# A change to a kernel

A Trainium2 kernel in raw Bass. Each change is traced through the code before it is run; then its result is given, and at the end why.

## The inputs

From the reference program:

~~~python
kernel_name = 'mk_flamingo_gated_d1_seqx_r2_4460f4'
~~~

The reference program's inputs, by name, type and shape:

~~~text
x: float32 [4, 1024, 512]
ctx_1024: float32 [4, 1024, 512]
g_xattn: float32 [1]
g_ffn: float32 [1]
L0_ffn_w_gate: float32 [1536, 512]
L0_ffn_w_up: float32 [1536, 512]
L0_ffn_w_down: float32 [512, 1536]
~~~

## The kernel

This version passes the check below. Parts that the changes do not touch are left out, as marked.

~~~python
from contextlib import ExitStack
import concourse.bass as bass
import numpy as np
from concourse import mybir
ALU = mybir.AluOpType
ACT = mybir.ActivationFunctionType
AX = mybir.AxisListType
F32 = mybir.dt.float32
F32R = mybir.dt.float32r
F16 = mybir.dt.float16
I16 = mybir.dt.int16
U16 = mybir.dt.uint16
RMAX = bass.bass_isa.ReduceOp.max
B, T, H, NH, HD, I = 4, 1024, 512, 16, 32, 1536
N = B * T
NT = N // 128
OT = I // 128
CC = H // 128
NCH = N // 512
MAGIC = 12582912.0
QMAX = 32767.0
SCALE = float(np.float32(1.0) / np.sqrt(np.float32(HD)))
# ... lines 23 to 70 stand in the diff
        self.hf, self.s = hf, s = g // 8, g % 8
        self.p, self.qc = p, qc = hf // 2, hf % 2
        w = 8 * qc + s
        self.inside = 0 <= hf < NHALF
        m = g + 8 + LEAD
        self.hm, self.im = m // 8, m % 8
        self.maxima = 0 <= self.hm < NHALF
        self.out = hf - 1 if s == 3 and 1 <= hf <= NHALF else None
        self.turn = None
        if w == 8 and 0 <= p and p + 2 < NQ:
            self.turn = (p + 2, 0)
        elif w == 0 and 0 <= p and p + 1 < NQ:
# ... lines 83 to 89 stand in the diff
            k = (0, 2, 6, 8, 10, 14).index(w)
            self.rope = (p + 2, k // 3, k % 3)
        elif -10 <= g <= -5:
            self.rope = (1, (g + 10) // 3, (g + 10) % 3)
        self.add = hf - 1 if s == 4 and 1 <= hf < NHALF else None
        self.norm = []
        if w >= 8 and 2 <= p + 3 < NQ:
# ... lines 97 to 114 left out
        if w >= 13 and 0 <= p < NQ:
            self.stats = (p, 0, w - 13)
        elif 5 <= w < 8 and 1 <= p <= NQ:
            self.stats = (p - 1, 1, w - 5)
        self.ln2 = []
# ... lines 120 to 134 stand in the diff
                if i + 1 + j < len(steps):
# ... lines 136 to 141 stand in the diff
        if st.maxima:
            uses += [("max", st.hm, 2 * st.im), ("max", st.hm, 2 * st.im + 1)]
        if st.out is not None:
            uses.append(("out", st.out))
        if st.turn is not None:
            uses.append(("turn", *st.turn))
        uses += [j for j in st.side if j[0] == "wturn"]
# ... lines 149 to 159 left out
def w_no(m, k):
    return 12 * m + k + 1
class Arena:
    def __init__(self, nc):
        self.nc, self.at, self.end = nc, (nc.sbuf_base + 63) // 64 * 64, nc.sbuf_usable_end // 64 * 64
# ... lines 165 to 170 left out
class Kernel:
    def __init__(self, nc, ctx, x, ctx_in, gx, gf, wg, wu, wd, cos_d, sin_d, id_d, bias_d, out):
# ... lines 173 to 183 left out
        self.wt_d = [[nc.dram_tensor(f"wt{m}{j}_scratch", (128, OT, H), F16).ap() for j in range(2)] for m in range(3)]
        self.quad = quad = [ctx.enter_context(nc.psum_tensor(f"quad{i}", [128, 1024], F32)) for i in range(4)]
        self.score = [quad[2][:, 0:512], quad[2][:, 512:1024]]
        self.num, self.den = quad[3][:, 0:512], quad[3][:, 512:1024]
        A = Arena(nc)
        self.ident = A("ident", [128, 128], F32)
# ... lines 190 to 202 left out
        self.wmx = A("wmx", [128, 12], F32)
# ... lines 204 to 212 left out
        self.QA = [A(f"QA{i}", [128, 2 * T], F32R) for i in range(4)]
        self.KA = [A(f"KA{i}", [128, 2 * T], F32R) for i in range(4)]
        self.Pb = [A(f"P{i}", [128, 4, 512], F32) for i in range(NP)]
        self.Ps = [A(f"Ps{i}", [128, 4, 512], F32) for i in range(2)]
# ... lines 217 to 222 stand in the diff
        self.st1 = [A(f"st1{i}", [128, 6], F32) for i in range(2)]
        self.st2 = A("st2", [128, 8, 4, 6], F32)
        self.rmx = A("rmx", [128, 8, 4], F32)
        self.rmn = A("rmn", [128, 8, 4], F32)
        self.ya = [A(f"ya{i}", [128, 8], F32) for i in range(4)]
        self.wsc = A("wsc", [128, 12 * 16], F32)
        self.wrc = A("wrc", [128, 12 * 16], F32)
# ... lines 230 to 236 stand in the diff
        self.xn = A("xn", [128, 8, 128], F32)
        self.t1 = [A(f"t1{i}", [128, 8, 128], F32) for i in range(2)]
        self.t2 = A("t2", [128, 8, 128], F32)
        self.hi = [A(f"hi{i}", [128, T], F32R) for i in range(2)]
        self.lo = [A(f"lo{i}", [128, T], F32R) for i in range(2)]
        gq_at = A.end - 2 * OT * N
        self.gq = nc.alloc_sbuf_tensor_at("gq", [128, OT, N], I16, offset=gq_at)
        A.at = early
        self.Wg = [A(f"Wg{i}", [128, OT, H], F16) for i in range(2)]
        self.xf = [A(f"xf{i}", [128, H], F32) for i in range(NXF)]
        A.at = start
# ... lines 248 to 259 left out
        A.at = gt_at
        self.Wd = [A(f"Wd{i}", [128, OT, H], F16) for i in range(2)]
        assert A.at <= gq_at
        A.at = start
        self.uf = [A(f"uf{i}", [128, GW], F32) for i in range(NUF)]
        self.uq = [A(f"uq{i}", [128, GW], I16) for i in range(NUQ)]
        self.oh = [A(f"oh{i}", [128, OT, 512], F16) for i in range(2)]
        self.ol = [A(f"ol{i}", [128, OT, 512], F16) for i in range(2)]
# ... lines 268 to 273 stand in the diff
            return ctx.enter_context(nc.semaphore(name))
        self.d_id, self.d_g, self.d_cs, self.d_bias = sem("d_id"), sem("d_g"), sem("d_cs"), sem("d_bias")
        self.d_cg = [sem(f"d_cg{i}") for i in range(3)]
        self.d_xg = [sem(f"d_xg{i}") for i in range(4)]
        self.d_xl = [sem(f"d_xl{i}") for i in range(NXL)]
        self.d_st = [sem(f"d_st{i}") for i in range(8)]
        self.d_crow = [sem(f"d_crow{i}") for i in range(2)]
        self.d_x2s = sem("d_x2s")
        self.d_wl = [sem(f"d_wl{i}") for i in range(NWL)]
        self.d_wh = [[sem(f"d_wh{i}{j}") for j in range(2)] for i in range(2)]
# ... lines 284 to 293 left out
        self.pe_tden, self.pe_tnum, self.pe_wturn = sem("pe_tden"), sem("pe_tnum"), sem("pe_wturn")
# ... lines 295 to 297 left out
        self.a_num, self.a_den, self.a_wh = sem("a_num"), sem("a_den"), sem("a_wh")
# ... lines 299 to 302 left out
        self.v_rope0, self.v_lo, self.v_max, self.v_cm, self.v_row = sem("v_rope0"), sem("v_lo"), sem("v_max"), sem("v_cm"), sem("v_row")
        self.v_rec, self.v_x2, self.v_x2b = sem("v_rec"), sem("v_x2"), sem("v_x2b")
        self.v_sum, self.v_st2, self.v_mv2, self.v_r2 = sem("v_sum"), sem("v_st2"), sem("v_mv2"), sem("v_r2")
        self.v_wmax, self.v_wsc, self.v_wmul, self.v_wrnd = sem("v_wmax"), sem("v_wsc"), sem("v_wmul"), sem("v_wrnd")
        self.v_wl, self.v_xc, self.v_xq, self.v_xlo = sem("v_wl"), sem("v_xc"), sem("v_xq"), sem("v_xlo")
        self.v_mx, self.v_sgq, self.v_gab, self.v_gmax = sem("v_mx"), sem("v_sgq"), sem("v_gab"), sem("v_gmax")
        self.v_g2, self.v_q, self.v_pab, self.v_pmax = sem("v_g2"), sem("v_q"), sem("v_pab"), sem("v_pmax")
# ... lines 310 to 313 left out
        self.g_wq, self.g_wall, self.g_red = sem("g_wq"), sem("g_wall"), sem("g_red")
    def bank(self, use, half):
        return self.quad[UNIT[use] % 2][:, 512 * half:512 * half + 512]
    def bank_release(self, use, half):
        n = UNIT[use] - 2
        while n >= 0:
# ... lines 320 to 324 left out
            if kind == "turn":
                return self.v_lo, turn_no(*a, half)
            if half == 0:
# ... lines 328 to 333 stand in the diff
        return self.w_in[2][128 * (k // 3):128 * (k // 3) + 128, 512 * (k % 3):512 * (k % 3) + 512]
# ... lines 335 to 338 left out
QS = {n: k for k, n in enumerate(
# ... lines 340 to 349 left out
    for step in range(1, 49):
# ... lines 351 to 365 left out
def sync_program(e, K):
# ... lines 367 to 380 left out
    def stack(p, h):
# ... lines 382 to 398 left out
        for i in range(2):
            b = 16 * i + 4 * (p % 4) + h
            e.dma_start(K.KA[k][96 + i:97 + i, c].bitcast(F32), K.biasr[b:b + 1, :].bitcast(F32)).then_inc(sem, 16)
    def write_rows(hf):
        p, qc, k = hf // 2, hf % 2, hf % 2
# ... lines 404 to 421 stand in the diff
                dst, src = K.wt_d[m][i][:, n, :], K.wh[n % 2][i][:, :]
            else:
                ct, pc = n // 3, n % 3
                dst = K.wt_d[m][i][:, 4 * pc:4 * pc + 4, 128 * ct:128 * ct + 128]
                src = K.wh[n % 2][i][:, :].rearrange("p (a n) -> p a n", a=4)
            if i == 0:
                e.wait_ge(K.a_wh, w_no(m, n))
            else:
                e.wait_ge(K.v_wl, w_no(m, n))
            e.dma_start(dst, src).then_inc(K.d_wh[n % 2][i], 16)
# ... lines 432 to 456 left out
    for st in STEPS:
# ... lines 458 to 473 left out
        if st.ffn_loads:
            for h in range(2):
                for i in range(2):
                    e.wait_ge(K.d_wh[h][i], 16 * 6)
# ... lines 478 to 483 left out
        for job in st.side:
            if job[0] == "load":
# ... lines 486 to 493 stand in the diff
        k = (12 * cp + ot) if dst_d is K.gate_d else 48 + 4 * ot + cp
        e.wait_ge(K.a_ev, k + 1)
        e.dma_start(dst_d[ot, :, 1024 * cp:1024 * cp + 1024], K.ev[k % NEV][:, :]).then_inc(K.d_ev[k % NEV], 16)
    def load_wu(ot):
        if ot == 0:
            e.wait_ge(K.pe_prj, 36)
# ... lines 500 to 506 stand in the diff
            e.dma_start(K.Wu[ot % 2][i][:, 0, :], K.wt_d[1][i][:, ot, :]).then_inc(K.d_Wu[ot % 2], 16)
    for n in range(NXF):
# ... lines 509 to 514 stand in the diff
            if cp < 3 and ot < 8:
                load_x(8 * cp + 8 + ot)
    def load_gate(n):
        cp, ot = n % 4, n // 4
        k = 12 * cp + ot
# ... lines 520 to 525 left out
    for ot in range(OT):
        if ot + 1 < OT:
            load_wu(ot + 1)
        for cp in range(4):
            store_projection((ot, cp), K.up_d)
            for n in GATE_PLAN[4 * ot + cp]:
                if n + 2 < 48:
# ... lines 533 to 538 stand in the diff
        n = uf_uses[0]
# ... lines 540 to 549 left out
        ch, ot = TODO[n]
# ... lines 551 to 586 left out
def tensor_program(e, K):
    ident = K.ident[:, :]
    def turn(p, w):
        use = ("turn", p, w)
        for half in range(2):
# ... lines 592 to 598 left out
            for i in range(4):
                mm = e.transpose(K.bank(use, half)[:, 128 * i:128 * i + 128], K.t1[w][:, 4 * half + i, :], ident)
            mm.then_inc(K.pe_turn, 1)
    def row_max(hm, u):
        p, qc, h, qt = hm // 2, hm % 2, u // 4, u % 4
# ... lines 604 to 606 left out
        use = ("max", hm, u)
        if qc == 0 and u % 4 == 0:
            e.wait_ge(K.d_st[2 * k + a], 128 * (p // 2) + 128)
        for c in range(2):
            if c == 0 or K.bank_release(use, 1) != K.bank_release(use, 0):
                e.wait_ge(*K.bank_release(use, c))
            mm = e.matmul(K.bank(use, c), K.QA[k][0:98, q0:q0 + 128], K.KA[k][0:98, a * T + 512 * c:a * T + 512 * c + 512],
                          start=True, stop=True)
        mm.then_inc(K.pe_max, 1)
    def score(hf, kt, h):
        p, qc, j, a = hf // 2, hf % 2, h // 2, h % 2
        k = 2 * (p % 2) + j
        n = score_no(hf, kt, h)
# ... lines 620 to 628 stand in the diff
    e.wait_ge(K.a_aux, 4)
    e.wait_ge(K.v_aux, 4)
    before = None
    for st in STEPS:
# ... lines 633 to 641 left out
        if before is not None and before.inside:
# ... lines 643 to 646 left out
            for h in range(4):
                mm = e.matmul(K.num[32 * h:32 * h + 32, :], K.cg[p % 3][:, kt, 32 * h:32 * h + 32],
                              K.Pb[before.g % NP][:, h, :], start=kt == 0, stop=kt == 7)
            mm.then_inc(K.pe_pv, 1)
        if st.out is not None:
            hf = st.out
            for half, src, sem, done in ((0, K.denT, K.a_den, K.pe_tden), (1, K.numT, K.a_num, K.pe_tnum)):
                ps = K.bank(("out", hf), half)
                e.wait_ge(*K.bank_release(("out", hf), half))
                e.wait_ge(sem, hf + 1)
                for i in range(4):
                    mm = e.transpose(ps[:, 128 * i:128 * i + 128], src[:, 128 * i:128 * i + 128], ident)
                mm.then_inc(done, 1)
        if st.turn is not None:
# ... lines 661 to 673 stand in the diff
                e.wait_ge(K.a_den, hf)
# ... lines 675 to 678 left out
            for h in range(4):
                mm = e.matmul(K.den[32 * h:32 * h + 32, :], K.ones[:, :], K.Ps[n % 2][:, h, :], start=n == 0, stop=n == 3)
# ... lines 681 to 693 stand in the diff
        mm.then_inc(K.pe_tx, 1)
    def project(k, W, wslot, cp, nq, between):
        z = k % nq
        for h in range(2):
            c0 = 1024 * cp + 512 * h
# ... lines 699 to 706 left out
            for n, (w_, x_, c) in enumerate(terms):
                mm = e.matmul(K.quad[z][:, 512 * h:512 * h + 512], w_[:, wslot, 128 * c:128 * c + 128], x_[:, c, c0:c0 + 512],
                              start=n == 0, stop=n == 11)
        mm.then_inc(K.pe_prj, 1)
    for n in range(4):
        turn_x(n)
    e.wait_ge(K.d_Wg, 32)
# ... lines 714 to 721 stand in the diff
            project(48 + 4 * ot + cp, K.Wu[ot % 2], 0, cp, 4, ())
    for ch in range(NCH):
        k = ch % 2
        for i in range(4):
            n = 4 * ch + i
            z = n % 8
            ps = K.quad[z // 2][:, 512 * (z % 2):512 * (z % 2) + 512]
# ... lines 729 to 735 left out
            for ot in range(OT):
                if i == 0:
                    e.wait_ge(K.v_ol, OT * ch + ot + 1)
                for o, r in ((K.oh, 0), (K.ol, 0), (K.oh, 1)):
                    mm = e.matmul(ps, o[k][:, ot, sl], K.Wd[r][:, ot, :], start=m == 0, stop=m == 3 * OT - 1)
                    m += 1
            mm.then_inc(K.pe_down, 1)
def scalar_program(e, K):
# ... lines 744 to 761 left out
    def exponent(hf, kt, h):
# ... lines 763 to 765 left out
        if h == 0 and n >= NP:
            m = n - NP
            e.wait_ge(K.pe_pv, m + 1)
            if m // 2 < 4 * (NHALF - 1):
                e.wait_ge(K.g_sum, m // 2 + 1)
# ... lines 771 to 776 stand in the diff
    for i in range(4):
        e.activation(K.QA[i][96:128, :], K.half[96:128, 0:1].to_broadcast([32, 2 * T]), ACT.Copy, scale=0.0, bias=1.0).then_inc(K.a_aux, 1)
    e.wait_ge(K.d_bias, 16)
    e.activation(K.biasr[:, :], K.Pb[NP - 1][0:32, 0:2, :].rearrange("p a n -> p (a n)"), ACT.Copy).then_inc(K.a_bias, 1)
# ... lines 781 to 784 left out
    for st in STEPS:
# ... lines 786 to 793 left out
        if st.den_out is not None:
# ... lines 795 to 798 left out
            e.activation(K.denT[:, :], K.den, ACT.Copy).then_inc(K.a_den, 1)
# ... lines 800 to 802 left out
        if st.turn is not None:
            turned(*st.turn, 0)
# ... lines 805 to 820 stand in the diff
        if k >= NEV:
            e.wait_ge(K.v_mx, k - NEV + 1)
            e.wait_ge(K.d_ev[k % NEV], 16 * (k // NEV))
        e.activation(K.ev[k % NEV][:, :], K.quad[k % nq][:, :], ACT.Copy).then_inc(K.a_ev, 1)
    e.wait_ge(K.d_x2s, 16 * NQ)
    for n in range(4):
        high_x(n)
    for cp in range(4):
        for ot in range(OT):
            if cp == ot == 0:
# ... lines 831 to 838 stand in the diff
    def sigmoid(n, i):
# ... lines 840 to 843 left out
        e.activation(K.sgm[n % NSG][:, :], view(n), ACT.Sigmoid, scale=sg).then_inc(K.a_sig, 1)
    e.wait_ge(K.v_q, Q_NO["g_r"])
    for ot in range(OT):
        for cp in range(4):
# ... lines 848 to 860 left out
    first, beside = g2_tail()
# ... lines 862 to 887 left out
        ch, ot = TODO[n]
# ... lines 889 to 897 left out
def vector_program(e, K):
    def row_stats(m):
        e.wait_ge(K.d_xl[m % NXL], 16 * (m // NXL) + 16)
        e.bn_stats(K.st1[m % 2][:, :], K.xl[m % NXL][:, :]).then_inc(K.v_st1, 1)
        e.wait_ge(K.v_st1, m + 1)
        e.bn_aggr(K.mv1[:, m, :], K.st1[m % 2][:, :]).then_inc(K.v_mv1, 1)
# ... lines 904 to 916 left out
    def layer_norm(job):
        what, n = job
        if what == "stat":
            row_stats(n)
        elif what == "r0":
            deviation_0(K.nwt, K.mv1, n, K.v_mv1, 8 * n + 8, K.v_r1, 6 * n)
        elif what == "r1":
            deviation_1(K.nwt, n, K.g_pow1, K.v_r1, 6 * n)
        elif what == "r2":
            deviation_2(K.nwt, K.rs1, n, K.v_r1, 6 * n)
            e.wait_ge(K.v_r1, 6 * n + 5)
            c = slice(8 * n, 8 * n + 8)
            e.scalar_tensor_tensor(K.nm1[:, c], K.mv1[:, c, 0], -1.0, K.rs1[:, c], ALU.mult, ALU.mult).then_inc(K.v_r1, 1)
    def row_max(hm, u):
        cm = K.cm[hm % 2]
        e.wait_ge(K.pe_max, max_no(hm, u))
        if u == 0:
            if hm < 2:
                e.wait_ge(K.v_cm, hm + 1)
            else:
                e.wait_ge(K.v_row, hm - 1)
        e.tensor_reduce(cm[:, u:u + 1], K.quad[UNIT["max", hm, u] % 2][:, :], AX.X, ALU.max).then_inc(K.v_max, 1)
# ... lines 939 to 945 stand in the diff
        e.wait_ge(K.a_hi, turn_no(p, w, half))
        if p > 0 and w == 0 and half == 0:
            for h in range(4):
                e.wait_ge(K.d_st[4 * ((p - 1) % 2) + h], 128 * ((p - 1) // 2) + 128)
        e.tensor_tensor(K.lo[w][:, c], K.bank(("turn", p, w), half), K.hi[w][:, c], ALU.subtract).then_inc(K.v_lo, 1)
    def centre_x(n):
# ... lines 952 to 954 left out
        e.tensor_scalar(K.xf[n % NXF][:, :], K.xf[n % NXF][:, :], K.mv2[:, n, 0:1], K.rs2[:, n:n + 1], ALU.subtract, ALU.mult).then_inc(K.v_xc, 1)
    for i in range(4):
# ... lines 957 to 965 stand in the diff
    cb = K.cos[:, :, :].unsqueeze(2).to_broadcast([128, 8, 4, HD])
    sb = K.sin[:, :, :].unsqueeze(2).to_broadcast([128, 8, 4, HD])
    e.wait_ge(K.d_cs, 32)
    e.wait_ge(K.a_xn, 8)
    e.tensor_tensor(o1, v, cb, ALU.mult).then_inc(K.v_rope0, 1)
    e.wait_ge(K.g_rope, 1)
    e.tensor_tensor(o2[:, :, :, 0:16], v[:, :, :, 16:32], sb[:, :, :, 0:16], ALU.mult).then_inc(K.v_rope0, 1)
    e.tensor_tensor(o2[:, :, :, 16:32], v[:, :, :, 0:16], sb[:, :, :, 16:32], ALU.mult).then_inc(K.v_rope0, 1)
    e.wait_ge(K.v_rope0, 3)
    e.tensor_tensor(K.t1[0][:, :, :], K.t1[0][:, :, :], K.t2[:, :, :], ALU.add).then_inc(K.v_rope0, 1)
# ... lines 976 to 978 left out
    def weight_now(job):
        what, m = job[:2]
# ... lines 981 to 991 stand in the diff
            e.tensor_scalar(K.wsc[:, :], K.wsc[:, :], 1.0 / 7.0, 1e-12, ALU.mult, ALU.max).then_inc(K.v_wsc, 1)
            e.wait_ge(K.v_wsc, 6 * m + 1)
            e.reciprocal(K.wrc[:, :], K.wsc[:, :]).then_inc(K.v_wsc, 1)
            e.tensor_reduce(wm[:, 4 * m:4 * m + 1], K.wsc[:, :], AX.X, ALU.max).then_inc(K.v_wsc, 1)
        elif what == "wnorm":
            e.wait_ge(K.g_wall, m + 1)
            e.tensor_scalar(wm[:, 4 * m + 2:4 * m + 3], wm[:, 4 * m + 1:4 * m + 2], 1.0 / 256.0, None, ALU.mult).then_inc(K.v_wsc, 1)
            e.wait_ge(K.v_wsc, 6 * m + 4)
# ... lines 1000 to 1022 stand in the diff
        base = 9 * b
        if stage == "a":
            e.wait_ge(K.v_st2, stats_no(4 * b + 3))
            e.tensor_reduce(ya[0][:, :], K.rmx[:, :, :], AX.X, ALU.max).then_inc(K.v_mv2, 1)
            e.tensor_reduce(ya[1][:, :], K.rmn[:, :, :], AX.X, ALU.min).then_inc(K.v_mv2, 1)
# ... lines 1028 to 1043 left out
    for st in STEPS:
# ... lines 1045 to 1047 left out
        if st.out is not None:
            hf = st.out
            p, qc = hf // 2, hf % 2
# ... lines 1051 to 1061 left out
            e.tensor_tensor(y.rearrange("p i (h d) -> p i h d", d=HD), num, K.rdn[:, :, :].unsqueeze(3).to_broadcast([128, 4, 4, HD]),
                            ALU.mult).then_inc(K.v_x2, 1)
            if hf == NHALF - 1:
                e.wait_ge(K.v_x2, hf + 1)
                e.tensor_tensor(y, y, K.xg[p % 4][:, 4 * qc:4 * qc + 4, :], ALU.add).then_inc(K.v_x2b, 1)
        if st.turn is not None:
# ... lines 1068 to 1075 stand in the diff
            layer_norm_2(b, stage)
        if st.ffn_loads:
            for n in range(NXF):
                centre_x(n)
# ... lines 1080 to 1085 stand in the diff
            n = st.sum[1]
            e.wait_ge(K.a_exp, score_no(st.hf, st.s, 3))
            e.wait_ge(K.pe_den, 4 * st.hf + n - 1)
            e.tensor_tensor(K.Ps[n % 2][:, :, :], K.Pb[(st.g - 1) % NP][:, :, :], K.Pb[st.g % NP][:, :, :], ALU.add).then_inc(K.v_sum, 1)
        if st.stats is not None:
            p, qc, part = st.stats
# ... lines 1092 to 1104 left out
    sc = {n: K.scalar(k) for n, k in QS.items()}
# ... lines 1106 to 1111 left out
    def quant_scale(b, f, names, ops):
        v, s, r0, r = (sc[n] for n in names)
        e.tensor_scalar(v, b, f, 1.0 / QMAX, ALU.mult, ALU.mult).then_inc(K.v_q, 1)
        e.wait_ge(K.v_q, Q_NO[ops[0]])
        e.tensor_scalar(s, v, 1e-12, None, ALU.max).then_inc(K.v_q, 1)
        e.wait_ge(K.v_q, Q_NO[ops[1]])
        e.reciprocal(r0, s).then_inc(K.v_q, 1)
        e.wait_ge(K.v_q, Q_NO[ops[2]])
        e.tensor_tensor(r, r0, f, ALU.mult).then_inc(K.v_q, 1)
    e.wait_ge(K.v_r2, 9 * B)
    b0 = global_max(K.ymax[:, :], "x_row")
    e.tensor_scalar(sc["sx"], b0, 1.0 / QMAX, 1e-12, ALU.mult, ALU.max).then_inc(K.v_q, 1)
    e.wait_ge(K.v_q, Q_NO["x_s"])
    e.reciprocal(sc["rx"], sc["sx"]).then_inc(K.v_q, 1)
    e.tensor_tensor(sc["fg"], sc["sx"], K.wmx[:, 2:3], ALU.mult).then_inc(K.v_q, 1)
    e.tensor_tensor(sc["fu"], sc["sx"], K.wmx[:, 6:7], ALU.mult).then_inc(K.v_q, 1)
    def quant_x(n):
        if n == 0:
            e.wait_ge(K.v_q, Q_NO["x_r"])
# ... lines 1131 to 1137 stand in the diff
    def largest(k, col):
        e.wait_ge(K.a_ev, k + 1)
        e.tensor_reduce(K.mxt[:, col:col + 1], K.ev[k % NEV][:, :], AX.X, ALU.max, apply_absolute_value=True).then_inc(K.v_mx, 1)
# ... lines 1141 to 1150 left out
    for cp in range(4):
        for ot in range(OT):
# ... lines 1153 to 1155 left out
            largest(12 * cp + ot, 4 * ot + cp)
            if cp < 3:
                n = 8 * cp + 8 + ot
                if 1 <= ot < 9:
                    centre_x(n - 1)
# ... lines 1161 to 1166 stand in the diff
    quant_scale(bg, sc["fg"], ("gv", "sg", "gr", "rg"), ("g_v", "g_s", "g_r0"))
    e.tensor_scalar(sc["f2"], sc["sg"], 1.0 / 65536.0, None, ALU.mult).then_inc(K.v_q, 1)
    def view(n):
        return K.gq[:, n // 4, GW * (n % 4):GW * (n % 4) + GW]
    def round_sigmoid(n, i):
        e.wait_ge(K.a_sig, i + 1)
        e.tensor_scalar(K.sgq[n % NSG][:, :], K.sgm[n % NSG][:, :], 65536.0, 65535.0, ALU.mult, ALU.min).then_inc(K.v_sgq, 1)
# ... lines 1174 to 1176 left out
        e.scalar_tensor_tensor(view(n), K.sgq[n % NSG][:, :], sc["r2"], view(n), ALU.mult, ALU.mult).then_inc(K.v_g2, 1)
    for ot in range(OT):
        for cp in range(4):
# ... lines 1180 to 1203 left out
    first, beside = g2_tail()
# ... lines 1205 to 1230 left out
        ch, ot = TODO[n]
# ... lines 1232 to 1237 left out
        ch, ot = TODO[n]
# ... lines 1239 to 1260 left out
def gpsimd_program(e, K):
    cb = K.cos[:, :, :].unsqueeze(2).to_broadcast([128, 8, 4, HD])
    sb = K.sin[:, :, :].unsqueeze(2).to_broadcast([128, 8, 4, HD])
    def rope(p, w, part):
        src = K.cg[p % 3] if w else K.xn
# ... lines 1266 to 1278 left out
        elif part == 1:
# ... lines 1280 to 1284 left out
            mm = e.tensor_tensor(o2[:, :, :, 16:32], v[:, :, :, 0:16], sb[:, :, :, 16:32], ALU.mult)
# ... lines 1286 to 1289 left out
        else:
# ... lines 1291 to 1294 left out
            e.tensor_tensor(K.t1[w][:, :, :], K.t1[w][:, :, :], K.t2[:, :, :], ALU.add).then_inc(K.g_rope, 1)
# ... lines 1296 to 1299 left out
    def power(nw, sem, count, out):
        if count == 1 and out is K.g_pow1:
# ... lines 1302 to 1307 stand in the diff
            rope(*st.rope)
        if st.add is not None:
            hf = st.add
            p, qc = hf // 2, hf % 2
            y = K.x2s[:, 4 * qc:4 * qc + 4, :]
            e.wait_ge(K.v_x2, hf + 1)
            e.tensor_tensor(y, y, K.xg[p % 4][:, 4 * qc:4 * qc + 4, :], ALU.add).then_inc(K.g_x2, 1)
        for b, stage in st.ln2:
            if stage == "r0":
                power(K.nwu, K.v_r2, 9 * b + 1, K.g_pow2)
# ... lines 1318 to 1337 stand in the diff
            e.wait_ge(K.a_exp, score_no(hf, st.s, 3))
            if k >= 2:
                e.wait_ge(K.pe_den, k - 1)
# ... lines 1341 to 1346 stand in the diff
    with ExitStack() as ctx:
        K = Kernel(nc, ctx, x, ctx_in, gx, gf, wg, wu, wd, cos_d, sin_d, id_d, bias_d, out)
        block = ctx.enter_context(nc.Block())
        @block.sync
        def _(e):
            sync_program(e, K)
        @block.tensor
        def _(e):
            tensor_program(e, K)
        @block.vector
        def _(e):
            vector_program(e, K)
        @block.scalar
        def _(e):
            scalar_program(e, K)
        @block.gpsimd
        def _(e):
            gpsimd_program(e, K)
_INS = ['x', 'ctx_1024', 'g_xattn', 'g_ffn', 'L0_ffn_w_gate', 'L0_ffn_w_up', 'L0_ffn_w_down']
def constants():
# ... lines 1367 to 1373 left out
    row = slope.astype(np.float32).astype(np.float64)[:, None] * (np.arange(T) - (T - 1))[None, :] / SCALE
# ... lines 1375 to 1379 left out
def kernel(**inputs):
# ... lines 1381 to 1387 left out
    for name, a in {**given, **constants()}.items():
        arrays[f"in_{name}_dram"] = a
        args.append(nc.dram_tensor(f"in_{name}_dram", a.shape, _mybir.dt.from_np(a.dtype), kind="ExternalInput").ap())
    args.append(nc.dram_tensor("out_0_dram", (B, T, H), _mybir.dt.float32, kind="ExternalOutput").ap())
# ... lines 1392 to 1394 left out
~~~

## The check

Each version is built for the chip and then run in the instruction-level simulator with its race detector on. The run must end, and the outputs must be finite and agree with the reference within bounds. A version can fail by a data race, a semaphore race, a deadlock, NaN or inf, wrong values, a read of memory that it has not written, or a refusal by the build. The simulator fills memory that was never written with NaN and refuses most reads of bytes that still belong to an earlier tile. The race detector takes semaphore waits and drains, with what follows from them, as order. Queue order serves between TensorE's matmuls and transposes, except in the row-tile case below; on another engine it does not order a compute instruction's write after an earlier compute instruction's read, whatever the distance. It also counts as data races, when nothing orders them, two engines on one PSUM bank and 32-partition quadrant, reads included; two matmuls from different row tiles of one tiling mode into one bank and quadrant; and two Pool instructions in which different Q7 cores both read or both write the same 16 partitions, the cores being counted from each operand's start partition. A wait on an engine's compute instruction covers its earlier compute instructions. Most reads of SBUF or PSUM bytes last written under another tensor's name are refused, padding included.

## Change 1, to the kernel above

~~~diff
--- before.py
+++ after.py
@@ -23,48 +23,56 @@
 NQ = B * NH // 4
 NHALF = 2 * NQ
 LEAD = 3
-NXL, NWL, NWQ, NP = 4, 3, 2, 4
+NXL, NWL, NWQ, NP = 4, 4, 2, 4
 NXF, NEV, GW = 4, 3, 1024
 NGT, NSG = 3, 2
 NUF, NUQ, NXR = 4, 3, 3
 LATE = 14
-def layer_norm_steps(first, last):
-    steps = []
-    for n in range(8 * first, 8 * last + 3):
-        step = []
-        if n < 8 * last:
-            step.append(("load", n))
-        if n >= 8 * first + 3:
-            m = n - 3
-            step.append(("stat", m))
-            if m % 8 == 7:
-                step.append(("r0", m // 8))
-        steps.append(step)
-        if step[-1][0] == "r0":
-            b = step[-1][1]
-            steps += [[], [("r1", b)], [("r2", b)]]
-    return steps
-def weight_steps(m):
-    steps, step = [], []
-    for k in range(14):
-        if k < 12:
-            step.append(("wload", m, k))
-        if k >= 2:
-            step.append(("wmax", m, k - 2))
-        if m < 2 or k % 2 == 1:
-            steps.append(step)
-            step = []
-    steps += [[("wscale", m)], [("wall", m), ("wload", m, 12)], [("wload", m, 13)]]
-    for k in range(14):
-        step = [("wnorm", m)] if k == 0 else []
-        if k + 2 < 12:
-            step.append(("wload", m, 14 + k))
-        if k >= 2:
-            step.append(("wturn", m, k - 2))
-        if k < 12:
-            step.append(("wround", m, k))
-        steps.append(step)
-    return steps
+def layer_norm_jobs():
+    jobs = {}
+    for n in range(8, NT):
+        g = n - 8
+        jobs.setdefault(g, []).append(("load", n))
+        jobs.setdefault(g + 2, []).append(("stat", n))
+        if n % 8 == 7:
+            for j, what in enumerate(("r0", "r1", "r2")):
+                jobs.setdefault(g + 3 + j, []).append((what, n // 8))
+    return jobs
+def gate_weight_jobs():
+    jobs = {}
+    def put(g, *job):
+        jobs.setdefault(g, []).append(job)
+    for k in range(OT):
+        put(32 + 2 * k, "wload", 0, k)
+        put(34 + 2 * k, "wmax", 0, k)
+    put(58, "wscale", 0)
+    put(59, "wall", 0)
+    put(61, "wnorm", 0)
+    for k in range(OT):
+        put(64 + 4 * k, "wload", 0, 12 + k)
+        put(67 + 4 * k, "wround", 0, k)
+        put(68 + 4 * k, "wscaled", 0, k)
+        put(70 + 4 * k, "wturn", 0, k)
+        put(72 + 4 * k, "wstore", 0, k)
+    return jobs
+def other_weight_jobs():
+    jobs = {}
+    def put(u, *job):
+        jobs.setdefault(u, []).append(job)
+    for m, u in ((1, 0), (2, 22)):
+        for k in range(OT):
+            put(u + k // 2, "wload", m, k)
+            put(u + k // 2 + 1, "wmax", m, k)
+        put(u + 7, "wscale", m)
+        put(u + 7, "wall", m)
+        put(u + 8, "wnorm", m)
+        for k in range(OT):
+            put(u + 7 + k, "wload", m, 12 + k)
+            put(u + 9 + k, "wround", m, k)
+            put(u + 9 + k, "wscaled", m, k)
+            put(u + 10 + k, "wturn", m, k)
+            put(u + 11 + k, "wstore", m, k)
+    return jobs
 class Step:
     def __init__(self, g):
         self.g = g
@@ -83,7 +91,6 @@
             self.turn = (p + 1, 1)
         elif g == -3:
             self.turn = (1, 0)
-        self.free_for_side = hf >= 0 and self.out is None and self.turn is None
         self.side = []
         self.rope = None
         if 0 <= p and p + 2 < NQ and w in (0, 2, 6, 8, 10, 14):
@@ -120,15 +127,9 @@
         self.ffn_loads = (hf, s) == (NHALF - 1, 6)
 def all_steps():
     steps = [Step(g) for g in range(-8 - LEAD, 8 * NHALF + 8)]
-    jobs = layer_norm_steps(1, B)
-    for m in range(3):
-        jobs += weight_steps(m)
-    k = 0
-    for st in steps:
-        if st.free_for_side and k < len(jobs):
-            st.side = jobs[k]
-            k += 1
-    assert k == len(jobs)
+    for jobs in (layer_norm_jobs(), gate_weight_jobs()):
+        for st in steps:
+            st.side += jobs.get(st.g, [])
     for i, st in enumerate(steps):
         if 8 * st.qc + st.s == 8 and 1 <= st.p <= NQ and st.p % 4 == 0:
             for j, stage in enumerate(("a", "r0", None, "r1", "r2")):
@@ -136,6 +137,19 @@
                     steps[i + 1 + j].ln2.append((st.p // 4 - 1, stage))
     return steps
 STEPS = all_steps()
+TILE_JOBS = other_weight_jobs()
+def x_tile(u):
+    cp, ot = u // OT, u % OT
+    return 8 * cp + 8 + ot - 2 if cp < 3 and 2 <= ot < 10 else None
+def turned_beside_gate():
+    found = [("x", n) for n in range(8)]
+    for u in range(48):
+        if x_tile(u) is not None:
+            found.append(("x", x_tile(u)))
+        found += [j for j in TILE_JOBS.get(u, []) if j[0] == "wturn"]
+    return found
+BESIDE = turned_beside_gate()
+BESIDE_NO = {job: n for n, job in enumerate(BESIDE)}
 def unit_uses():
     uses = [("turn", 0, 1), ("turn", 0, 0)]
     for st in STEPS:
@@ -217,6 +231,7 @@
         self.numT = A("numT", [128, 512], F32)
         self.denT = A("denT", [128, 512], F32)
         self.rdn = A("rdn", [128, 4, 4], F32)
+        x2s_at = A.at
         self.x2s = A("x2s", [128, 8, 128], F32)
         self.cm = [A(f"cm{i}", [128, 32], F32) for i in range(2)]
         self.crow = [A(f"crow{i}", [128, 32], F32) for i in range(2)]
@@ -230,7 +245,7 @@
         x_and_w = A.at
         self.xl = [A(f"xl{i}", [128, H], F32) for i in range(NXL)]
         A.at = x_and_w
-        self.wl = [A(f"wl{i}", [128, 512], F32) for i in range(NWL)]
+        self.wl = [A(f"wl{i}", [128, 512], F32) for i in range(3)]
         self.wq = [A(f"wq{i}", [128, 512], F32) for i in range(NWQ)]
         self.wh = [[A(f"wh{i}{j}", [128, 512], F16) for j in range(2)] for i in range(2)]
         early = A.at
@@ -268,6 +283,8 @@
         self.oq = [A(f"oq{i}", [128, 512], I16) for i in range(2)]
         self.xr2 = [A(f"xr2{i}", [128, H], F32) for i in range(NXR)]
         assert A.at <= gt_at
+        A.at = x2s_at
+        self.wl.append(A("wl3", [128, 512], F32))
         self.prt = [self.ol[0][:, 4 * i:4 * i + 4, :].rearrange("p a n -> p (a n)").bitcast(F32) for i in range(2)]
         self.pab = [self.ol[1][:, 2 * i:2 * i + 2, :].rearrange("p a n -> p (a n)").bitcast(I16) for i in range(2)]
         def sem(name):
@@ -328,6 +345,20 @@
                 return self.v_wl, w_no(*a)
             n -= 2
         return None
+    def beside_bank(self, job):
+        z = BESIDE_NO[job] % 2
+        return self.quad[3][:, 512 * z:512 * z + 512]
+    def beside_release(self, job):
+        n = BESIDE_NO[job] - 2
+        if n < 0:
+            return None
+        return (self.v_xlo, BESIDE[n][1] + 1) if BESIDE[n][0] == "x" else (self.v_wl, w_no(*BESIDE[n][1:]))
+    def w_buffer(self, m, k):
+        if m == 0:
+            return k % 3, k // 3, (0, k - 3) if k >= 3 else None
+        n = 24 * (m - 1) + k
+        old = ((n - 4) // 24 + 1, (n - 4) % 24) if n >= 4 else (0, 21 + n) if n < 3 else None
+        return n % 4, n // 4 + (8 if n % 4 < 3 else 0), old
     def w_tile(self, m, k):
         if m < 2:
             return self.w_in[m][128 * k:128 * k + 128, :]
@@ -404,18 +435,21 @@
         e.wait_ge(K.v_row, hf + 1)
         for j in range(2):
             row = K.QA[2 * (p % 2) + j][98:99, T * qc:T * qc + T].bitcast(F32).rearrange("o (n i q) -> o i n q", n=8, q=32)
-            for i in range(4):
-                e.dma_start(row[:, i], K.crow[k][32 * i + 8 * j:32 * i + 8 * j + 8, :]).then_inc(K.d_crow[k], 16)
+            src = K.crow[k][:, :].rearrange("(i n) q -> i n q", i=4)[:, 8 * j:8 * j + 8]
+            e.dma_start(row[0], src).then_inc(K.d_crow[k], 16)
     def load_weight(m, k):
-        n = 24 * m + k
-        m0, k0 = (n - NWL) // 24, (n - NWL) % 24
-        if n < NWL:
+        z, use, old = K.w_buffer(m, k)
+        if (m, k) == (0, 0):
             e.wait_ge(K.v_st1, NT)
-        elif k0 < 12:
-            e.wait_ge(K.v_wmax, w_no(m0, k0))
-        else:
-            e.wait_ge(K.g_wq, w_no(m0, k0 - 12))
-        e.dma_start(K.wl[n % NWL][:, :], K.w_tile(m, k % 12)).then_inc(K.d_wl[n % NWL], 16)
+        if (m, k) == (1, 3):
+            e.wait_ge(K.v_st2, 12 * NQ)
+        if old is not None:
+            m0, k0 = old
+            if k0 < 12:
+                e.wait_ge(K.v_wmax, w_no(m0, k0))
+            else:
+                e.wait_ge(K.g_wq, w_no(m0, k0 - 12))
+        e.dma_start(K.wl[z][:, :], K.w_tile(m, k % 12)).then_inc(K.d_wl[z], 16)
     def store_weight(m, n):
         for i in range(2):
             if m < 2:
@@ -486,8 +520,7 @@
                 load_rows(job[1])
             if job[0] == "wload":
                 load_weight(*job[1:])
-        for job in st.side:
-            if job[0] == "wturn":
+            if job[0] == "wstore":
                 store_weight(*job[1:])
     def store_projection(n, dst_d):
         ot, cp = n
@@ -500,7 +533,7 @@
             e.wait_ge(K.a_xhi, NT)
             for h in range(2):
                 for i in range(2):
-                    e.wait_ge(K.d_wh[h][i], 16 * 18)
+                    e.wait_ge(K.d_wh[h][i], 16 * 12)
         if ot >= 2:
             e.wait_ge(K.pe_prj, 48 + 4 * (ot - 2) + 4)
         for i in range(2):
@@ -509,6 +542,11 @@
         load_x(n + NXF)
     for cp in range(4):
         for ot in range(OT):
+            for job in TILE_JOBS.get(12 * cp + ot, []):
+                if job[0] == "wload":
+                    load_weight(*job[1:])
+                if job[0] == "wstore":
+                    store_weight(*job[1:])
             if (cp, ot) == (3, 6):
                 load_wu(0)
             store_projection((ot, cp), K.gate_d)
@@ -533,6 +571,9 @@
                     load_gate(n + 2)
             if 4 * ot + cp + 1 == 32:
                 e.wait_ge(K.a_gq, 48)
+                for h in range(2):
+                    for i in range(2):
+                        e.wait_ge(K.d_wh[h][i], 16 * 18)
                 e.dma_start(K.Wd[0][:, :, :], K.wt_d[2][0]).then_inc(K.d_Wd, 16)
     uf_uses = [0]
     def load_up(ot, sl, w):
@@ -620,9 +661,14 @@
         if n > 2:
             e.wait_ge(K.a_exp, n - 2)
         if kt == 0 and h == 0:
-            e.wait_ge(K.d_crow[hf % 2], 128 * (hf // 2) + 128)
+            e.wait_ge(K.d_crow[hf % 2], 32 * (hf // 2) + 32)
         e.matmul(K.score[a], K.KA[k][0:99, a * T + 128 * kt:a * T + 128 * kt + 128],
                  K.QA[k][0:99, T * qc + 512 * a:T * qc + 512 * a + 512], start=True, stop=True).then_inc(K.pe_score, 1)
+    def turn_weight(m, n, ps):
+        e.wait_ge(K.g_wq, w_no(m, n))
+        for i in range(4):
+            mm = e.transpose(ps[:, 128 * i:128 * i + 128], K.wq[n % NWQ][:, 128 * i:128 * i + 128], ident)
+        mm.then_inc(K.pe_wturn, 1)
     e.wait_ge(K.d_id, 16)
     for w in (1, 0):
         turn(0, w)
@@ -661,13 +707,8 @@
             turn(*st.turn)
         for job in st.side:
             if job[0] == "wturn":
-                m, n = job[1:]
-                ps = K.bank(job, 0)
                 e.wait_ge(*K.bank_release(job, 0))
-                e.wait_ge(K.g_wq, w_no(m, n))
-                for i in range(4):
-                    mm = e.transpose(ps[:, 128 * i:128 * i + 128], K.wq[n % NWQ][:, 128 * i:128 * i + 128], ident)
-                mm.then_inc(K.pe_wturn, 1)
+                turn_weight(*job[1:], K.bank(job, 0))
         if st.dens is not None:
             hf, n = st.dens
             if n == 0 and hf > 0:
@@ -681,13 +722,12 @@
             mm.then_inc(K.pe_den, 1)
         before = st
     def turn_x(n):
-        z = n % 2
-        ps = K.quad[3][:, 512 * z:512 * z + 512]
+        ps = K.beside_bank(("x", n))
         if n < 2:
             e.wait_ge(K.a_den, NHALF)
             e.wait_ge(K.a_num, NHALF)
         else:
-            e.wait_ge(K.v_xlo, n - 1)
+            e.wait_ge(*K.beside_release(("x", n)))
         e.wait_ge(K.v_xq, n + 1)
         for a in range(4):
             mm = e.transpose(ps[:, 128 * a:128 * a + 128], K.xf[n % NXF][:, 128 * a:128 * a + 128], ident)
@@ -714,8 +754,13 @@
     for cp in range(4):
         for ot in range(OT):
             project(12 * cp + ot, K.Wg, ot, cp, 3, range(4, 8) if cp == ot == 0 else ())
-            if cp < 3 and 2 <= ot < 10:
-                turn_x(8 * cp + 8 + ot - 2)
+            if x_tile(12 * cp + ot) is not None:
+                turn_x(x_tile(12 * cp + ot))
+            for job in TILE_JOBS.get(12 * cp + ot, []):
+                if job[0] == "wturn":
+                    e.wait_ge(*K.beside_release(job))
+                    turn_weight(*job[1:], K.beside_bank(job))
+    e.wait_ge(K.v_wl, 36)
     for ot in range(OT):
         e.wait_ge(K.d_Wu[ot % 2], 32 * (ot // 2) + 32)
         for cp in range(4):
@@ -771,6 +816,11 @@
             else:
                 e.wait_ge(K.v_sum, m // 2 - 4 * (NHALF - 1) + 1)
         e.activation(K.Pb[pb][:, h, :], K.score[h % 2], ACT.Exp, scale=SCALE).then_inc(K.a_exp, 1)
+    def high_weight(m, n, ps):
+        e.wait_ge(K.pe_wturn, w_no(m, n))
+        if 6 * m + n // 2 > 0:
+            e.wait_ge(K.d_wh[n % 2][0], 16 * (6 * m + n // 2))
+        e.activation(K.wh[n % 2][0][:, :], ps, ACT.Copy).then_inc(K.a_wh, 1)
     e.wait_ge(K.d_g, 32)
     e.activation(K.tg[:, :], K.gg[:, :], ACT.Tanh).then_inc(K.a_tg, 1)
     e.wait_ge(K.g_half, 1)
@@ -805,16 +855,12 @@
             turned(*st.turn, 1)
         for job in st.side:
             if job[0] == "wturn":
-                m, n = job[1:]
-                e.wait_ge(K.pe_wturn, w_no(m, n))
-                if 6 * m + n // 2 > 0:
-                    e.wait_ge(K.d_wh[n % 2][0], 16 * (6 * m + n // 2))
-                e.activation(K.wh[n % 2][0][:, :], K.bank(job, 0), ACT.Copy).then_inc(K.a_wh, 1)
+                high_weight(*job[1:], K.bank(job, 0))
         for p, i in st.norm:
             normalize(p, i, i + 1)
     def high_x(n):
         e.wait_ge(K.pe_tx, n + 1)
-        src = K.quad[3][:, 512 * (n % 2):512 * (n % 2) + 512].rearrange("p (a n) -> p a n", a=4)
+        src = K.beside_bank(("x", n)).rearrange("p (a n) -> p a n", a=4)
         e.activation(K.x_hi[:, :, 128 * n:128 * n + 128], src, ACT.Copy, bias=-MAGIC).then_inc(K.a_xhi, 1)
     def evict(k, nq):
         e.wait_ge(K.pe_prj, k + 1)
@@ -831,8 +877,11 @@
                 for n in range(4, 8):
                     high_x(n)
             evict(12 * cp + ot, 3)
-            if cp < 3 and 2 <= ot < 10:
-                high_x(8 * cp + 8 + ot - 2)
+            if x_tile(12 * cp + ot) is not None:
+                high_x(x_tile(12 * cp + ot))
+            for job in TILE_JOBS.get(12 * cp + ot, []):
+                if job[0] == "wturn":
+                    high_weight(*job[1:], K.beside_bank(job))
     sg, rg, ru = K.scalar(QS["sg"]), K.scalar(QS["rg"]), K.scalar(QS["ru"])
     def view(n):
         return K.gq[:, n // 4, GW * (n % 4):GW * (n % 4) + GW]
@@ -939,7 +988,7 @@
     def turn_rows(hm):
         e.wait_ge(K.v_max, max_no(hm, 15))
         if hm >= 2:
-            e.wait_ge(K.d_crow[hm % 2], 128 * (hm // 2))
+            e.wait_ge(K.d_crow[hm % 2], 32 * (hm // 2))
         e.transpose(K.crow[hm % 2][:, :], K.cm[hm % 2][:, :]).then_inc(K.v_row, 1)
     def low_part(p, w, half):
         c = slice(512 * half, 512 * half + 512)
@@ -957,9 +1006,10 @@
         e.memset(K.KA[i][96:128, :].bitcast(F32), -1.0).then_inc(K.v_aux, 1)
     for i in range(2):
         e.memset(K.cm[i][:, :], 0.0).then_inc(K.v_cm, 1)
-    for step in layer_norm_steps(0, 1):
-        for job in step:
-            layer_norm(job)
+    for n in range(8):
+        row_stats(n)
+    for what in ("r0", "r1", "r2"):
+        layer_norm((what, 0))
     v = K.xn[:, :, :].rearrange("p i (h d) -> p i h d", d=HD)
     o1 = K.t1[0][:, :, :].rearrange("p i (h d) -> p i h d", d=HD)
     o2 = K.t2[:, :, :].rearrange("p i (h d) -> p i h d", d=HD)
@@ -981,11 +1031,11 @@
         wm = K.wmx
         if what == "wmax":
             k = job[2]
-            n = 24 * m + k
-            e.wait_ge(K.d_wl[n % NWL], 16 * (n // NWL) + 16)
+            z, use, _ = K.w_buffer(m, k)
+            e.wait_ge(K.d_wl[z], 16 * use + 16)
             if k == 0 and m > 0:
                 e.wait_ge(K.g_wq, 12 * m)
-            e.tensor_reduce(K.wsc[:, 16 * k:16 * k + 16], K.wl[n % NWL][:, :].rearrange("p (b e) -> p b e", e=32), AX.X, ALU.max,
+            e.tensor_reduce(K.wsc[:, 16 * k:16 * k + 16], K.wl[z][:, :].rearrange("p (b e) -> p b e", e=32), AX.X, ALU.max,
                             apply_absolute_value=True).then_inc(K.v_wmax, 1)
         elif what == "wscale":
             e.wait_ge(K.v_wmax, 12 * m + 12)
@@ -1000,23 +1050,20 @@
             e.reciprocal(wm[:, 4 * m + 3:4 * m + 4], wm[:, 4 * m + 2:4 * m + 3]).then_inc(K.v_wsc, 1)
             e.wait_ge(K.v_wsc, 6 * m + 5)
             e.tensor_scalar(K.wsc[:, :], K.wsc[:, :], wm[:, 4 * m + 3:4 * m + 4], None, ALU.mult).then_inc(K.v_wsc, 1)
-    def weight_late(job):
-        what, m, k = job
-        if what == "wturn":
-            h = k % 2
-            e.wait_ge(K.a_wh, w_no(m, k))
-            if 6 * m + k // 2 > 0:
-                e.wait_ge(K.d_wh[h][1], 16 * (6 * m + k // 2))
-            e.tensor_tensor(K.wh[h][1][:, :], K.bank(job, 0), K.wh[h][0][:, :], ALU.subtract).then_inc(K.v_wl, 1)
-        elif what == "wround":
-            n = 24 * m + 12 + k
-            j = n % NWL
-            blk = K.wl[j][:, :].rearrange("p (b e) -> p b e", e=32)
-            rb = K.wrc[:, 16 * k:16 * k + 16].unsqueeze(2).to_broadcast([128, 16, 32])
-            e.wait_ge(K.d_wl[j], 16 * (n // NWL) + 16)
-            e.tensor_tensor(blk, blk, rb, ALU.mult).then_inc(K.v_wmul, 1)
-            e.wait_ge(K.v_wmul, w_no(m, k))
-            e.tensor_scalar(K.wl[j][:, :], K.wl[j][:, :], MAGIC, MAGIC, ALU.add, ALU.subtract).then_inc(K.v_wrnd, 1)
+    def low_weight(m, k, ps):
+        h = k % 2
+        e.wait_ge(K.a_wh, w_no(m, k))
+        if 6 * m + k // 2 > 0:
+            e.wait_ge(K.d_wh[h][1], 16 * (6 * m + k // 2))
+        e.tensor_tensor(K.wh[h][1][:, :], ps, K.wh[h][0][:, :], ALU.subtract).then_inc(K.v_wl, 1)
+    def round_weight(m, k):
+        z, use, _ = K.w_buffer(m, 12 + k)
+        blk = K.wl[z][:, :].rearrange("p (b e) -> p b e", e=32)
+        rb = K.wrc[:, 16 * k:16 * k + 16].unsqueeze(2).to_broadcast([128, 16, 32])
+        e.wait_ge(K.d_wl[z], 16 * use + 16)
+        e.tensor_tensor(blk, blk, rb, ALU.mult).then_inc(K.v_wmul, 1)
+        e.wait_ge(K.v_wmul, w_no(m, k))
+        e.tensor_scalar(K.wl[z][:, :], K.wl[z][:, :], MAGIC, MAGIC, ALU.add, ALU.subtract).then_inc(K.v_wrnd, 1)
     def layer_norm_2(b, stage):
         s = slice(8 * b, 8 * b + 8)
         ya = K.ya
@@ -1068,8 +1115,8 @@
             low_part(*st.turn, 0)
             low_part(*st.turn, 1)
         for job in st.side:
-            if job[0] in ("wturn", "wround"):
-                weight_late(job)
+            if job[0] == "wturn":
+                low_weight(*job[1:], K.bank(job, 0))
         if st.rows is not None:
             turn_rows(st.rows)
         for b, stage in st.ln2:
@@ -1080,6 +1127,8 @@
         for job in st.side:
             if job[0] in ("stat", "r0", "r1", "r2"):
                 layer_norm(job)
+            elif job[0] == "wround":
+                round_weight(*job[1:])
             else:
                 weight_now(job)
         if st.sum is not None and st.hf == NHALF - 1:
@@ -1131,7 +1180,7 @@
         e.wait_ge(K.v_xc, n + 1)
         e.tensor_scalar(K.xf[n % NXF][:, :], K.xf[n % NXF][:, :], sc["rx"], MAGIC, ALU.mult, ALU.add).then_inc(K.v_xq, 1)
     def low_x(n):
-        src = K.quad[3][:, 512 * (n % 2):512 * (n % 2) + 512].rearrange("p (a n) -> p a n", a=4)
+        src = K.beside_bank(("x", n)).rearrange("p (a n) -> p a n", a=4)
         c = slice(128 * n, 128 * n + 128)
         e.wait_ge(K.a_xhi, n + 1)
         e.scalar_tensor_tensor(K.x_lo[:, :, c], src, MAGIC, K.x_hi[:, :, c], ALU.subtract, ALU.subtract).then_inc(K.v_xlo, 1)
@@ -1161,6 +1210,13 @@
                     quant_x(n - 1)
                 if 2 <= ot < 10:
                     low_x(n - 2)
+            for job in TILE_JOBS.get(12 * cp + ot, []):
+                if job[0] == "wturn":
+                    low_weight(*job[1:], K.beside_bank(job))
+                elif job[0] == "wround":
+                    round_weight(*job[1:])
+                else:
+                    weight_now(job)
     e.wait_ge(K.v_mx, 48)
     bg = global_max(K.mxt[:, :], "g_row")
     e.wait_ge(K.v_q, Q_NO["fu"])
@@ -1302,6 +1358,21 @@
             e.wait_ge(K.g_half, 1)
         e.wait_ge(sem, count)
         e.tensor_tensor(nw[1][:, :], nw[0][:, :], K.half[:, :], ALU.pow).then_inc(out, 1)
+    def weight(job):
+        if job[0] == "wall":
+            m = job[1]
+            e.wait_ge(K.v_wsc, 6 * m + 3)
+            e.partition_all_reduce(K.wmx[:, 4 * m + 1:4 * m + 2], K.wmx[:, 4 * m:4 * m + 1], 128, RMAX).then_inc(K.g_wall, 1)
+        elif job[0] == "wscaled":
+            m, k = job[1:]
+            blk = K.wl[K.w_buffer(m, 12 + k)[0]][:, :].rearrange("p (b e) -> p b e", e=32)
+            scale = K.wsc[:, 16 * k:16 * k + 16].unsqueeze(2).to_broadcast([128, 16, 32])
+            e.wait_ge(K.v_wrnd, w_no(m, k))
+            if k == 0:
+                e.wait_ge(K.v_wsc, 6 * m + 6)
+            if w_no(m, k) > NWQ:
+                e.wait_ge(K.pe_wturn, w_no(m, k) - NWQ)
+            e.tensor_tensor(K.wq[k % NWQ][:, :].rearrange("p (b e) -> p b e", e=32), blk, scale, ALU.mult).then_inc(K.g_wq, 1)
     power(K.nwt, K.v_r1, 1, K.g_pow1)
     for st in STEPS:
         if st.rope is not None:
@@ -1318,20 +1389,8 @@
         for job in st.side:
             if job[0] == "r0":
                 power(K.nwt, K.v_r1, 6 * job[1] + 1, K.g_pow1)
-            elif job[0] == "wall":
-                m = job[1]
-                e.wait_ge(K.v_wsc, 6 * m + 3)
-                e.partition_all_reduce(K.wmx[:, 4 * m + 1:4 * m + 2], K.wmx[:, 4 * m:4 * m + 1], 128, RMAX).then_inc(K.g_wall, 1)
-            elif job[0] == "wround":
-                m, k = job[1:]
-                blk = K.wl[(24 * m + 12 + k) % NWL][:, :].rearrange("p (b e) -> p b e", e=32)
-                scale = K.wsc[:, 16 * k:16 * k + 16].unsqueeze(2).to_broadcast([128, 16, 32])
-                e.wait_ge(K.v_wrnd, w_no(m, k))
-                if k == 0:
-                    e.wait_ge(K.v_wsc, 6 * m + 6)
-                if w_no(m, k) > NWQ:
-                    e.wait_ge(K.pe_wturn, w_no(m, k) - NWQ)
-                e.tensor_tensor(K.wq[k % NWQ][:, :].rearrange("p (b e) -> p b e", e=32), blk, scale, ALU.mult).then_inc(K.g_wq, 1)
+            else:
+                weight(job)
         if st.sum is not None and st.hf < NHALF - 1:
             hf, n = st.sum
             k = 4 * hf + n
@@ -1341,6 +1400,10 @@
             e.tensor_tensor(K.Ps[n % 2][:, :, :], K.Pb[(st.g - 1) % NP][:, :, :], K.Pb[st.g % NP][:, :, :], ALU.add).then_inc(K.g_sum, 1)
     power(K.nwu, K.v_r2, 9 * (B - 1) + 1, K.g_pow2)
     for n, name in enumerate(("x_row", "g_row", "h_row", "u_row", "o_row")):
+        if n == 1:
+            for u in range(48):
+                for job in TILE_JOBS.get(u, []):
+                    weight(job)
         e.wait_ge(K.v_q, Q_NO[name])
         e.partition_all_reduce(K.red[2 * n + 1][:, :], K.red[2 * n][:, :], 128, RMAX).then_inc(K.g_red, 1)
 def flamingo_block_kernel(nc, x, ctx_in, gx, gf, wg, wu, wd, cos_d, sin_d, id_d, bias_d, out):
~~~

### Trace

1. Hunks in order.
- Constants and job lists: NWL becomes 4, and weights 1 and 2 move from attention steps to the 48 gate tiles (`TILE_JOBS`).
- `Step`/`all_steps`: jobs are keyed by g.
- `x_tile`, `BESIDE`: one sequence alternating the two halves of quad[3].
- Arena: `x2s_at`; wl has three buffers plus `wl3` laid over x2s.
- `beside_release`, `w_buffer`: new release and slot arithmetic.
- Sync: one crow DMA replaces four (counts 128 to 32); new `load_weight`; "wstore" jobs; `load_wu` waits 16 * 12 in place of 16 * 18 on d_wh; the 16 * 18 wait moves to before the Wd load.
- Tensor, scalar, vector, Pool: `turn_weight`, `high_weight`, `low_weight`, `round_weight`, `weight` are factored out and also called from the tile loops; PE gains `e.wait_ge(K.v_wl, 36)`.

2. Weight slots. m=0: z = k%3, use = k//3, so slots 0 to 2 get uses 0..7 for k 0..23. m=1, k=0: n=0, slot 0, use 8, old (0,21), wait g_wq ≥ 10. k=3: slot 3, use 0. k=4: slot 0, use 9, old (1,0), wait v_wmax ≥ 13. m=2, k=0: n=24, slot 0, use 14, old n=20 = (1,20), whose use was 13. m=2, k=23: n=47, slot 3, use 11. The d_wl counts 16*use+16 match, and each load waits for its predecessor's reader, so no two loads of a slot overlap.

3. Does the tile schedule deadlock? m=1: loads 0..11 at u=0..5, maxima at 1..6, wscale/wall at 7, wnorm 8, rounds 9..20, turns 10..21, stores 11..22. Load n=16 at u=11 needs g_wq(1,0), from the round at u=9. Sync holds no store of a later tile in front of it. m=2: loads start at 22, turns 32..43, stores 33..44. Maximum k=0 waits g_wq ≥ 24, which Pool gives for the job at u=20. Pool runs all of it between x_row and g_row; g_row needs v_mx ≥ 48, after the jobs on Vector. No cycle is visible.

4. PSUM beside the gate. `project(..., 3, ...)` uses quads 0 to 2; BESIDE alternates the halves of quad[3]. x 0..7 come first, and x 8 at u=2 takes number 8 and waits on x 6. In each tile PE, ScalarE and VectorE all do x before wturn. `low_weight` waits a_wh before reading and the next writer waits v_wl, so ScalarE's read is covered too. The up phase uses quad[3] as well: `e.wait_ge(K.v_wl, 36)` follows the last turn (u=43) and the last x (u=33). This closes.

5. wl3 over x2s. The load (1,3) waits `K.v_st2, 12 * NQ`; what the stats read, and whether sync has waited for the d_x2s stores before it, stands in left-out lines. ScalarE does wait `K.d_x2s, 16 * NQ` before its first x, but load (1,3) at u=1 waits directly only for v_st2. wl3 is written by the DMA before it is read, so the naming rule is met. The place stays undecided.

6. The crow DMA. The source is `(i n) q -> i n q` sliced to [4, 8, 32], so its second dimension steps one partition. The Trainium skill's DMA Bandwidth & Descriptors page says a non-leading dimension that steps partitions builds and runs, but the engine takes the partition from dim 0 only, so the data come from other bytes of the same partition. On the chip this is wrong. Whether the simulator models it or walks the pattern flat is not shown. The size is right either way: 1024 elements on both sides, 2 DMAs of 16 per row, hence 32. A risk of another kind, not certain here.

7. What did the removed wait order? Formerly `load_wu(0)` at (cp, ot) = (3, 6) waited `K.d_wh[h][i], 16 * 18` on sync, so every weight store had finished reading wh before any later sync DMA, the gate loads of the up phase among them. Now it waits 16 * 12, which covers m=0 and m=1 only (6 per matrix per buffer), and the 18 wait stands after `e.wait_ge(K.a_gq, 48)`. Does anything write over wh before that?

8. Addresses. wh is allocated in Arena order after QA and KA (8 buffers of 8 KiB = 64 KiB), Pb (32), Ps (16), numT/denT (4), x2s (4), wsc/wrc (1.5), three wl (6), two wq (4): at least 131.5 KiB above the base. gq takes 2*12*4096 = 96 KiB down from A.end. With usable space of about 208 KiB it starts near 112 KiB; even with all 224 KiB it would start at 128 KiB. So wh lies inside gq, whichever end holds. Nothing printed moves it: `early = A.at` comes directly after wh.

9. Who writes gq? The 48 a_gq increments mark the quantised gate tiles, written by ScalarE after `e.wait_ge(K.v_q, Q_NO["g_r"])`, all before sync's new wait. What orders the last wh stores before them? The stores of (2,10) and (2,11) are issued at u=43 and u=44; they are the 18th on d_wh[0][*] and d_wh[1][*]. `high_weight` and `low_weight` wait at most 16*(6*2+5) = 16*17. PE waits v_wl 36, which is the writing of wh, not its DMA read. Pool's g_row and Vector's g_r know a_wh and v_wl only. The gate loads follow the stores on sync's queue, but the DMA page says DMAs of one queue are not ordered by completion; only the full semaphore count is.

10. Could a left-out line hold that wait? Lines 520 to 525 and 848 to 860 are unchanged, and formerly the 18 wait in `load_wu(0)` already covered them through the gate loads. The only printed 18 wait now comes after a_gq ≥ 48, which is too late for every write it should guard. The DMA reads of wh and ScalarE's writes of gq are therefore unordered. The author kept the DRAM dependency of Wd on the stores and lost the SBUF one.

11. Weighing. The wh/gq overlap is unordered on every schedule and the detector goes by order, so it should be reported even if the stores finish in time. The crow pattern would come earlier, as wrong data or a refusal, if the simulator follows the chip's partition rule; that is unknown. Slots, PSUM and the schedule close. The forecast is a data race between the last weight stores and the quantised gate.

Verdict before the run: it fails with a data race (chance of passing: 17 in 100).

### Result

The version was refused by the build.

~~~text
AssertionError: Cannot rearrange SBTensorHandle or PSumTensorHandle across different partitions
  line 1413, in flamingo_block_kernel: @block.sync
  line 1415, in _: sync_program(e, K)
  line 499, in sync_program: write_rows(st.rows)
  line 438, in write_rows: src = K.crow[k][:, :].rearrange("(i n) q -> i n q", i=4)[:, 8 * j:8 * j + 8]
~~~

## Trying a fix

Step 6 doubted this source: `write_rows` steps `K.crow[k]` over partitions in a later dimension, and `rearrange` refuses it. Four partition slices and counts of 128 must return. Step 3 missed that `sc["fu"]` reads `K.wmx[:, 6:7]` before weight 1's `wnorm` at tile 8; it moves behind the tiles.

~~~diff
--- before.py
+++ after.py
@@ -436,6 +436,6 @@
         for j in range(2):
             row = K.QA[2 * (p % 2) + j][98:99, T * qc:T * qc + T].bitcast(F32).rearrange("o (n i q) -> o i n q", n=8, q=32)
-            src = K.crow[k][:, :].rearrange("(i n) q -> i n q", i=4)[:, 8 * j:8 * j + 8]
-            e.dma_start(row[0], src).then_inc(K.d_crow[k], 16)
+            for i in range(4):
+                e.dma_start(row[:, i], K.crow[k][32 * i + 8 * j:32 * i + 8 * j + 8, :]).then_inc(K.d_crow[k], 16)
     def load_weight(m, k):
         z, use, old = K.w_buffer(m, k)
@@ -662,5 +662,5 @@
             e.wait_ge(K.a_exp, n - 2)
         if kt == 0 and h == 0:
-            e.wait_ge(K.d_crow[hf % 2], 32 * (hf // 2) + 32)
+            e.wait_ge(K.d_crow[hf % 2], 128 * (hf // 2) + 128)
         e.matmul(K.score[a], K.KA[k][0:99, a * T + 128 * kt:a * T + 128 * kt + 128],
                  K.QA[k][0:99, T * qc + 512 * a:T * qc + 512 * a + 512], start=True, stop=True).then_inc(K.pe_score, 1)
@@ -989,5 +989,5 @@
         e.wait_ge(K.v_max, max_no(hm, 15))
         if hm >= 2:
-            e.wait_ge(K.d_crow[hm % 2], 32 * (hm // 2))
+            e.wait_ge(K.d_crow[hm % 2], 128 * (hm // 2))
         e.transpose(K.crow[hm % 2][:, :], K.cm[hm % 2][:, :]).then_inc(K.v_row, 1)
     def low_part(p, w, half):
@@ -1174,5 +1174,4 @@
     e.reciprocal(sc["rx"], sc["sx"]).then_inc(K.v_q, 1)
     e.tensor_tensor(sc["fg"], sc["sx"], K.wmx[:, 2:3], ALU.mult).then_inc(K.v_q, 1)
-    e.tensor_tensor(sc["fu"], sc["sx"], K.wmx[:, 6:7], ALU.mult).then_inc(K.v_q, 1)
     def quant_x(n):
         if n == 0:
@@ -1218,4 +1217,5 @@
                 else:
                     weight_now(job)
+    e.tensor_tensor(sc["fu"], sc["sx"], K.wmx[:, 6:7], ALU.mult).then_inc(K.v_q, 1)
     e.wait_ge(K.v_mx, 48)
     bg = global_max(K.mxt[:, :], "g_row")
~~~

Eight DMAs of 16 per half give 128, which both waits count. `fu` follows `wnorm`, whose own wait on v_wsc covers column 6; v_q keeps its order if no left-out line of the tile loop counts it. Step 9's race is doubtful: within a ring a gate load's write follows the earlier stores' reads, and ScalarE likely waits for that load. That and the reuse of x2s remain the risks; a pass is more likely than not. Chance of passing: 66 in 100.

The patched version passed the check.

The run confirms that the version now builds and passes, with the wait on `d_wh` left after `a_gq`; it was not run on a chip. The slices cure the refusal but give up the merged DMA: eight per half in place of two. Moving `fu` was not tested alone, so its need rests on the code. The forecast's "ScalarE likely waits for that load" guesses at left-out lines; a printed wait in `evict` gives the order without it.

## Why change 1 failed

The builder does not let an SBUF handle be rearranged across partitions, a rule that comes from the message. Before the change, each DMA took a plain slice of 8 partitions, and the split stood on the free dimension of the `QA` row. The skill's DMA page says that such a view builds and mis-addresses; here the builder refused it.

By the code, a second fault stood behind it, which no run showed by itself: a read must follow the write that supplies it in the same program. Before the change, weight 1's "wnorm" ran among the attention steps, ahead of `fu`.

On a chip. The build refuses this version, so no program exists and nothing reaches a chip.

The trace in hindsight. Step 6 stood at the right line with the right geometry, but named no refusal; step 11 named one only as a side possibility. The split of dim 0 of `crow` is seen in the code alone and meets the builder ahead of any race.

Steps 9 to 11 called the wh/gq overlap unordered "on every schedule". The patched version keeps those lines and passed. Step 9 asked for completion where only the stores' reads of wh matter: within one ring, a later packet's write comes after an earlier packet's read. At tile 44 sync issues the last weight store and then a projection store; both move 128 partitions, so they use the same rings. `evict` for tile 47 waits for that projection store with `e.wait_ge(K.d_ev[k % NEV], 16 * (k // NEV))`, ahead of ScalarE's wait for `g_r`, after which step 9 places the writes of gq. So printed lines give the order that steps 9 to 11 denied.

Step 3 looked for cycles in the moved jobs, not for early readers of their results, and so passed over `e.tensor_tensor(sc["fu"], sc["sx"], K.wmx[:, 6:7], ALU.mult)`.

To carry over. When several SBUF DMAs are merged into one through a rearrange, check whether the split axis is the partition axis, since this builder refuses it. When jobs move later, check every reader of what they write. Before calling a DMA's read unordered, look for a later DMA that uses the same rings and whose completion is awaited.
